# Start-up reordering of the attention phase: constant loads split over separate semaphores, weight halves prepared separately, K-bias matmul order, PE warm-up transposes

A Trainium2 kernel in raw Bass, reviewed for correctness before it was run.

## The reference

~~~python
import numpy as np
import jax
import jax.numpy as jnp
def _softmax(x, axis=-1):
    return jax.nn.softmax(x, axis=axis)
def _gelu(x):
    return jax.nn.gelu(x, approximate=True)
def _silu(x):
    return jax.nn.silu(x)
def _sigmoid(x):
    return jax.nn.sigmoid(x)
def _layernorm(x, axis=-1, eps=1e-05):
    m = jnp.mean(x, axis=axis, keepdims=True)
    v = jnp.var(x, axis=axis, keepdims=True)
    return (x - m) / jnp.sqrt(v + eps)
def _scatter_add(tgt, idx, src, axis=0):
    return tgt.at[idx].add(src)
def _segment_sum(src, seg, n):
    return jax.ops.segment_sum(src, seg, n)
kernel_name = 'mk_seq_postln_d1_jaxref_r4_7e9052'
def setup_inputs(seed: int=0):
    np.random.seed(seed)
    _w = jnp.asarray
    def _L0_attn_setup():
        import jax, jax.numpy as jnp
        import numpy as np
        B, S, D, H = (2, 512, 256, 16)
        DEPTH = D // H
        EPS = 1e-06
        def _split_heads(t):
            b, s, _ = t.shape
            return t.reshape(b, s, H, DEPTH).transpose(0, 2, 1, 3)
        key = jax.random.key(seed)
        ks = jax.random.split(key, 6)
        glorot = lambda k: jax.random.uniform(k, (D, D), jnp.float32, -1.0, 1.0) * np.sqrt(6.0 / (D + D))
        return {'x': jax.random.normal(ks[0], (B, S, D), jnp.float32), 'Wq': glorot(ks[1]), 'bq': jnp.zeros((D,), jnp.float32), 'Wk': glorot(ks[2]), 'bk': jnp.zeros((D,), jnp.float32), 'Wv': glorot(ks[3]), 'bv': jnp.zeros((D,), jnp.float32), 'Wo': glorot(ks[4]), 'bo': jnp.zeros((D,), jnp.float32), 'gamma': jnp.ones((D,), jnp.float32), 'beta': jnp.zeros((D,), jnp.float32)}
    _L0_attn_in = _L0_attn_setup()
    def _L0_ffn_setup():
        import jax, jax.numpy as jnp
        import numpy as np
        BLOCK = 16
        _GRID = jnp.array([0.0, 0.5, 1.0, 1.5, 2.0, 3.0, 4.0, 6.0], dtype=jnp.float32)
        _MID = jnp.array([0.25, 0.75, 1.25, 1.75, 2.5, 3.5, 5.0], dtype=jnp.float32)
        def fp4_quant_dequant(x):
            shape = x.shape
            xb = x.reshape(shape[:-1] + (shape[-1] // BLOCK, BLOCK))
            scale = jnp.max(jnp.abs(xb), axis=-1, keepdims=True) / 6.0
            scale = jnp.maximum(scale, jnp.float32(1e-12))
            xn = xb / scale
            idx = jnp.searchsorted(_MID, jnp.abs(xn))
            q = _GRID[idx] * jnp.sign(xn) * scale
            return q.reshape(shape)
        def fp4_linear(x, w):
            xq = fp4_quant_dequant(x)
            wq = fp4_quant_dequant(w)
            return jnp.einsum('bsk,nk->bsn', xq, wq)
        key = jax.random.key(seed)
        k1, k2, k3, k4 = jax.random.split(key, 4)
        H, I = (256, 704)
        x = jax.random.normal(k1, (4, 1024, H), dtype=jnp.float32)
        w_gate = jax.random.normal(k2, (I, H), dtype=jnp.float32) * 0.02
        w_up = jax.random.normal(k3, (I, H), dtype=jnp.float32) * 0.02
        w_down = jax.random.normal(k4, (H, I), dtype=jnp.float32) * 0.02
        return {'x': x, 'w_gate': w_gate, 'w_up': w_up, 'w_down': w_down}
    _L0_ffn_in = _L0_ffn_setup()
    _d = {'L0_attn_x': _L0_attn_in['x'], 'L0_attn_Wq': _L0_attn_in['Wq'], 'L0_attn_bq': _L0_attn_in['bq'], 'L0_attn_Wk': _L0_attn_in['Wk'], 'L0_attn_bk': _L0_attn_in['bk'], 'L0_attn_Wv': _L0_attn_in['Wv'], 'L0_attn_bv': _L0_attn_in['bv'], 'L0_attn_Wo': _L0_attn_in['Wo'], 'L0_attn_bo': _L0_attn_in['bo'], 'L0_attn_gamma': _L0_attn_in['gamma'], 'L0_attn_beta': _L0_attn_in['beta'], 'L0_ffn_w_gate': _L0_ffn_in['w_gate'], 'L0_ffn_w_up': _L0_ffn_in['w_up'], 'L0_ffn_w_down': _L0_ffn_in['w_down']}
    _x0 = _d['L0_attn_x']
    _d['L0_attn_x'] = jax.random.normal(jax.random.fold_in(jax.random.key(seed), 1), (8, 1024, 256), dtype=_x0.dtype)
    del _x0
    return _d
def reference(L0_attn_x, L0_attn_Wq, L0_attn_bq, L0_attn_Wk, L0_attn_bk, L0_attn_Wv, L0_attn_bv, L0_attn_Wo, L0_attn_bo, L0_attn_gamma, L0_attn_beta, L0_ffn_w_gate, L0_ffn_w_up, L0_ffn_w_down):
    def _L0_attn_ref(x, Wq, bq, Wk, bk, Wv, bv, Wo, bo, gamma, beta):
        import jax, jax.numpy as jnp
        import numpy as np
        B, S, D, H = (2, 512, 256, 16)
        DEPTH = D // H
        EPS = 1e-06
        def _split_heads(t):
            b, s, _ = t.shape
            return t.reshape(b, s, H, DEPTH).transpose(0, 2, 1, 3)
        b, s, d = x.shape
        q = _split_heads(x @ Wq + bq)
        k = _split_heads(x @ Wk + bk)
        v = _split_heads(x @ Wv + bv)
        q = jax.nn.elu(q) + 1.0
        k = jax.nn.elu(k) + 1.0
        k = k / jnp.sqrt(jnp.sum(k * k, axis=-1, keepdims=True) + EPS)
        scores = jnp.einsum('bhqd,bhkd->bhqk', q, k)
        attn = jnp.einsum('bhqk,bhkd->bhqd', scores, v)
        attn = attn.transpose(0, 2, 1, 3).reshape(b, s, d)
        out = attn @ Wo + bo
        y = x + out
        mu = jnp.mean(y, axis=-1, keepdims=True)
        var = jnp.mean(jnp.square(y - mu), axis=-1, keepdims=True)
        return (y - mu) / jnp.sqrt(var + EPS) * gamma + beta
    def _L0_ffn_ref(x, w_gate, w_up, w_down):
        import jax, jax.numpy as jnp
        import numpy as np
        BLOCK = 16
        _GRID = jnp.array([0.0, 0.5, 1.0, 1.5, 2.0, 3.0, 4.0, 6.0], dtype=jnp.float32)
        _MID = jnp.array([0.25, 0.75, 1.25, 1.75, 2.5, 3.5, 5.0], dtype=jnp.float32)
        def fp4_quant_dequant(x):
            shape = x.shape
            xb = x.reshape(shape[:-1] + (shape[-1] // BLOCK, BLOCK))
            scale = jnp.max(jnp.abs(xb), axis=-1, keepdims=True) / 6.0
            scale = jnp.maximum(scale, jnp.float32(1e-12))
            xn = xb / scale
            idx = jnp.searchsorted(_MID, jnp.abs(xn))
            q = _GRID[idx] * jnp.sign(xn) * scale
            return q.reshape(shape)
        def fp4_linear(x, w):
            xq = fp4_quant_dequant(x)
            wq = fp4_quant_dequant(w)
            return jnp.einsum('bsk,nk->bsn', xq, wq)
        gate = fp4_linear(x, w_gate)
        y = fp4_linear(x, w_up)
        h = jax.nn.silu(gate) * y
        return fp4_linear(h, w_down)
    x = L0_attn_x
    x = _layernorm(x + _L0_attn_ref(x, L0_attn_Wq, L0_attn_bq, L0_attn_Wk, L0_attn_bk, L0_attn_Wv, L0_attn_bv, L0_attn_Wo, L0_attn_bo, L0_attn_gamma, L0_attn_beta), axis=-1)
    x = _layernorm(x + _L0_ffn_ref(x, L0_ffn_w_gate, L0_ffn_w_up, L0_ffn_w_down), axis=-1)
    return x
_drawn_inputs = setup_inputs
def setup_inputs(seed=0):
    import zlib
    import numpy as np
    out = dict(_drawn_inputs(seed))
    spreads = {'L0_attn_bq': (0.0, 0.603),
     'L0_attn_bk': (0.0, 0.8),
     'L0_attn_bv': (0.0, 0.1),
     'L0_attn_bo': (0.0, 0.8),
     'L0_attn_gamma': (1.0, 0.2),
     'L0_attn_beta': (0.0, 0.1)}
    factors = {}
    for name, (base, spread) in spreads.items():
        noise = np.random.default_rng([zlib.crc32(name.encode()), seed]).standard_normal(out[name].shape)
        drawn = base * np.exp(spread * noise) if base else spread * noise
        out[name] = jnp.asarray(drawn.astype(out[name].dtype))
    for name, factor in factors.items():
        out[name] = (out[name] * factor).astype(out[name].dtype)
    return out
~~~

## The kernel before

This version passed the check below.

Parts that the change does not touch are left out, as marked.

~~~python
from contextlib import ExitStack
import concourse.bass as bass
from concourse import mybir
F32 = mybir.dt.float32
F32R = mybir.dt.float32r
F16 = mybir.dt.float16
BF16 = mybir.dt.bfloat16
U16 = mybir.dt.uint16
ALU = mybir.AluOpType
ACT = mybir.ActivationFunctionType
AX = mybir.AxisListType
P = 128
BLK = 16
HD = 16
EPS_K = 1e-6
EPS_LN = 1e-5
SCALE_MIN = 1e-12
NUDGE = 1.0 + 2.0 ** -21
F16_ONE = 2.0 ** -14
ROUND_HALF = 256.0
ROUND_MASK = 0xFE00
def after(eng, sem, count):
    if count > 0:
        eng.wait_ge(sem, count)
def build(nc, x, Wq, bq, Wk, bk, Wv, bv, Wo, bo, gamma, beta, w_gate, w_up, w_down, out):
    B, S, D = x.shape
    I = w_gate.shape[0]
    KT = D // P
    TPB = S // P
    T = B * TPB
    NP = T // 2
    PPB = TPB // 2
    LAG = 4
    VW = D + I
    VB, VC = VW // BLK, 8
    XC = D // P
    HC = VC - XC
    G0, G1 = 512, I - 512
    RW, RN = 64, VW // 64
    XR = D // RW
# ... lines 41 to 43 left out
    x_plus = nc.dram_tensor("x_plus_scratch", (NP, P, 4 * D), F32, kind="Internal").ap()
    with ExitStack() as ctx:
        def sb(name, shape, dt=F32):
            return ctx.enter_context(nc.sbuf_tensor(name, shape, dt))
        def sem(name):
            return ctx.enter_context(nc.semaphore(name))
# ... lines 50 to 75 left out
        ARENA = 10200
# ... lines 77 to 105 left out
        NW = 2 * I * D // P + D * I // P
# ... lines 107 to 113 left out
        NB = NW // BLK
# ... lines 115 to 122 left out
        def lines(a):
            return a.rearrange("p (r c) -> p r c", c=RW)
        xT_hi, xT_lo = (a[:, :].rearrange("p (k n) -> p k n", k=KT) for a in (actT_hi, actT_lo))
        vT_hi, vT_lo = (a[:, :].rearrange("p (s c n) -> p s c n", s=2, c=VC) for a in (actT_hi, actT_lo))
        def f32(a):
            return a.bitcast(F32)
        ps = ctx.enter_context(nc.psum_tensor("banks", [P, 8, 512], F32))
        X_BANK, KV_ACC, KV_BANK, Q_BANK = 0, 1, 2, 6
        G_BANK, U_BANK, GU_BANK, T_BANK, AT_BANK, DN_BANK = 6, 7, 0, 4, 2, (3, 1)
        wk_in, wv_in, wq_in, wffn_in, consts_in, rows_in = (
            sem(n) for n in ("wk_in", "wv_in", "wq_in", "wffn_in", "consts_in", "rows_in"))
        consts_set, small_set, cols_set, mask_s = sem("consts_set"), sem("small_set"), sem("cols_set"), sem("mask")
        watt_hi, watt_lo = sem("watt_hi"), sem("watt_lo")
        rows_zero, rows_st_s, rows_hi_s, rows_lo_s, rows_s = sem("rows_zero"), sem("rows_whole"), sem("rows_hi"), sem("rows_lo"), sem("rows_done")
        w_amax, w_nudged, w_scale_s, w_scaled, w_f16, w_half, w_rounded, w_deq = (
            sem(n) for n in ("w_amax", "w_nudged", "w_scales", "w_scaled", "w_f16", "w_half", "w_rounded", "w_deq"))
        wT_ps, wT_hi, wT_lo = sem("wT_ps"), sem("wT_hi"), sem("wT_lo")
        x_in = [sem(f"x_in{i}") for i in range(PPB)]
        xT_ps, xT_hi_s, xT_lo_s = sem("xT_ps"), sem("xT_hi_done"), sem("xT_lo_done")
        kv_ps, k_exp, k_feat, v_s, k_sq, k_ssq, k_se, k_log, k_seed = (
# ... lines 143 to 159 left out
        GU_TILES = 2 * I // P
        DW = KT * I
        CW = 384
        NCH = NW // CW
        CH = [(c * CW, (c + 1) * CW) for c in range(NCH)]
        WG = []
# ... lines 166 to 173 left out
        WG_STEP = {5 + g if g < 4 else 6 + g: g for g in range(len(WG))}
# ... lines 175 to 180 left out
        def there(t):
            return 0 <= t < T
        def pair(p):
            return 0 <= p < NP
        def joint(n):
# ... lines 186 to 200 left out
        FIRST, LAST = -9, T + 5
        MERGE = NP - 1
        TAIL = 5
        block = ctx.enter_context(nc.Block())
        @block.sync
        def _(sp):
            def load_x(p):
                b, r = p // PPB, p % PPB
                sp.dma_start(xin[:, 2 * r:2 * r + 2, :],
                             x_rows[b * P:(b + 1) * P, 2 * r * D:(2 * r + 2) * D]).then_inc(x_in[r], 16)
            load_x(0)
            sp.dma_start(wkv_st[:, :, 0:D], Wk.rearrange("(k p) n -> p k n", p=P)).then_inc(wk_in, 16)
            sp.dma_start(wkv_st[:, :, D:2 * D], Wv.rearrange("(k p) n -> p k n", p=P)).then_inc(wv_in, 16)
            load_x(1)
            sp.dma_start(wq_st, Wq.rearrange("(k p) n -> p k n", p=P)).then_inc(wq_in, 16)
            load_x(2)
            load_x(3)
            gu = wraw[:, DW:NW].rearrange("p (i d) -> p i d", d=D)
            whole, part = I // P, I % P
            sp.dma_start(wraw[:, 0:DW].rearrange("p (n c) -> p n c", n=KT),
                         w_down.rearrange("(n p) c -> p n c", p=P)).then_inc(wffn_in, 16)
            sp.dma_start(gu[:, 0:whole, :], w_gate[0:whole * P, :].rearrange("(i p) d -> p i d", p=P)).then_inc(wffn_in, 16)
            sp.dma_start(gu[0:part, whole, :], w_gate[whole * P:I, :]).then_inc(wffn_in, 16)
            sp.dma_start(gu[part:P, whole, :], w_up[0:P - part, :]).then_inc(wffn_in, 16)
            sp.dma_start(gu[:, whole + 1:GU_TILES, :],
                         w_up[P - part:I, :].rearrange("(i p) d -> p i d", p=P)).then_inc(wffn_in, 16)
            for p in range(NP):
                sp.wait_ge(xb_s, 2 * p + 2)
                sp.dma_start(x_plus[p], xs[:, p % 2, :, :, :].rearrange("p j k d -> p (j k d)")).then_inc(xs_out[p % 2], 16)
                if p + PPB < NP:
                    sp.wait_ge(xT_ps, p + 1)
                    load_x(p + PPB)
            for i in range(2):
                sp.wait_ge(xs_out[i], 16 * NP // 2)
            for t in range(FIRST, LAST + 2):
                if (t + 9) % 2 == 0 and pair((t + 9) // 2):
                    q = (t + 9) // 2
                    after(sp, w1_s, 2 * q - 2)
                    sp.dma_start(xs[:, q % 2, :, :, :].rearrange("p j k d -> p (j k d)"), x_plus[q]).then_inc(xs_in[q % 2], 16)
                if t % 2 == 0 and pair((t - 8) // 2):
                    r = (t - 8) // 2
                    sp.wait_ge(ob_s, 2 * r + 2)
                    sp.dma_start(out_rows[r // PPB * P:(r // PPB + 1) * P, r % PPB * 2 * D:(r % PPB + 1) * 2 * D],
                                 ob[:, r % 2, :, :].rearrange("p j d -> p (j d)")).then_inc(stored[r % 2], 16)
            for i in range(2):
                sp.wait_ge(stored[i], 16 * NP // 2)
        @block.tensor
        def _(pe):
            def split_product(dst, stat, mov, n, begun=False, shared=False):
                for k in range(n):
                    (sh, sl), (mh, ml) = stat(k), mov(k)
                    nc.tensor.matmul(dst, sl, mh, start=(k == 0 and not begun), stop=False, skip_group_check=shared)
                    nc.tensor.matmul(dst, sh, ml, start=False, stop=False, skip_group_check=shared)
                    last = nc.tensor.matmul(dst, sh, mh, start=False, stop=(k == n - 1), skip_group_check=shared)
                return last
            def x_transpose(p):
                r = p % PPB
                pe.wait_ge(x_in[r], 16 * (p // PPB + 1))
                after(pe, xT_lo_s, p)
                for k in range(KT):
                    for jj in range(2):
                        last = nc.tensor.transpose(ps[:, X_BANK, (2 * k + jj) * P:(2 * k + jj + 1) * P],
                                                   xin[:, 2 * r + jj, k * P:(k + 1) * P], ident[:, :])
                last.then_inc(xT_ps, 1)
            def kv_project(p):
                pe.wait_ge(xT_lo_s, p + 1)
                after(pe, k_feat, p - 1)
                after(pe, v_s, p - 1)
                for jj in range(2):
                    bank = kv_banks(p) + jj
                    c = slice((p % PPB) * 2 * P + jj * P, (p % PPB) * 2 * P + (jj + 1) * P)
                    nc.tensor.matmul(ps[:, bank, 0:D], rows[:, D:], rows[:, 0:D], start=True, stop=False,
                                     skip_group_check=True)
                    last = split_product(ps[:, bank, :], lambda k: (xT_hi[:, k, c], xT_lo[:, k, c]),
                                         lambda k: (wkv_hi[:, k, :], wkv_lo[:, k, :]), KT, begun=True, shared=True)
                last.then_inc(kv_ps, 1)
            def kv_accumulate(p):
                pe.wait_ge(k_hat, p + 1)
                pe.wait_ge(v_s, p + 1)
                if p % PPB == 0:
                    after(pe, kvt_s, p // PPB)
                for jj in range(2):
                    for m in range(KT):
                        c = slice(m * P, (m + 1) * P)
                        last = nc.tensor.matmul(ps[:, KV_ACC, c], vb[:, p % 3, jj, c],
                                                khat[:, p % 2, jj * D + m * P:jj * D + (m + 1) * P],
                                                start=(p % PPB == 0 and jj == 0 and m == 0),
                                                stop=(p % PPB == PPB - 1 and jj == 1), skip_group_check=True)
                last.then_inc(kv_acc, 1)
            def q_project(u):
                g, m = u // KT, u % KT
                pe.wait_ge(xT_lo_s, 2 * g + 2)
                after(pe, q_feat, u - 1)
                if m == 0:
                    after(pe, mo_sb, (u - 6) // 4 + 1 if u >= 6 else 0)
                c = slice((g % 2) * 512, (g % 2 + 1) * 512)
                split_product(ps[:, Q_BANK + m, :],
                              lambda k: (wq_hi[:, k, m * P:(m + 1) * P], wq_lo[:, k, m * P:(m + 1) * P]),
                              lambda k: (xT_hi[:, k, c], xT_lo[:, k, c]), KT).then_inc(q_ps, 1)
            def kv_out(b):
                pe.wait_ge(kvt_s, b + 1)
                pe.wait_ge(q_feat, min(4 * b + 5, NP - 1))
                for m in range(KT):
                    last = nc.tensor.matmul(ps[:, Q_BANK, m * D:(m + 1) * D], kvt[:, m, :], wo_sb[:, m, :],
                                            start=True, stop=True)
                last.then_inc(mo_ps, 1)
            def weights_turn(g):
                pe.wait_ge(w_deq, wg_chunks(g))
                after(pe, wT_lo, g)
                for i, c in enumerate(WG[g][0]):
                    last = nc.tensor.transpose(ps[:, X_BANK, i * P:(i + 1) * P], wraw[:, c:c + P], ident[:, :])
                last.then_inc(wT_ps, 1)
            def first(p):
                if pair(p + 1):
                    if p - 1 in WG_STEP:
                        pe.wait_ge(wT_lo, WG_STEP[p - 1] + 1)
                    x_transpose(p + 1)
                if p == 0:
                    pe.wait_ge(watt_lo, 1)
                    pe.wait_ge(rows_s, 2)
                if pair(p):
                    kv_project(p)
                if p in WG_STEP:
                    pe.wait_ge(xT_lo_s, p + 2)
                    weights_turn(WG_STEP[p])
                if pair(p - 2):
                    kv_accumulate(p - 2)
                if p == 1:
                    pe.wait_ge(watt_lo, 2)
                if pair(p - 1):
                    q_project(p - 1)
                if p >= 6 and (p - 6) % PPB == 0:
                    kv_out((p - 6) // PPB)
            def attend(u):
                pe.wait_ge(mo_sb, u // TPB + 1)
                pe.wait_ge(q_feat, 2 * (u // 4) + 2)
                after(pe, y1_s, u)
                if u == 0:
                    pe.wait_ge(k_feat, MERGE)
                    pe.wait_ge(v_s, MERGE)
                for m in range(KT):
                    last = nc.tensor.matmul(ps[:, AT_BANK, 0:D], resid[:, u, m * P:(m + 1) * P], mo[:, u // TPB, m, :],
                                            start=(m == 0), stop=(m == KT - 1))
                last.then_inc(o_ps, 1)
            def gate_up(t, part):
                s = t % 2
                if part < 2:
                    after(pe, h_s, 2 * t - 1)
                    c = slice(part * I, part * I + G0)
                    split_product(ps[:, (G_BANK, U_BANK)[part], :], lambda k: (vT_hi[:, s, k, :], vT_lo[:, s, k, :]),
                                  lambda k: (wgu_hi[:, k, c], wgu_lo[:, k, c]), KT).then_inc(gu_ps, 1)
                else:
                    after(pe, h_s, 2 * t)
                    tails = [w[:, :, :].rearrange("p k (w c) -> p k w c", w=2)[:, :, :, G0:I] for w in (wgu_hi, wgu_lo)]
                    split_product(ps[:, GU_BANK, 0:2 * G1].rearrange("p (w c) -> p w c", w=2),
                                  lambda k: (vT_hi[:, s, k, :], vT_lo[:, s, k, :]),
                                  lambda k: (tails[0][:, k, :, :], tails[1][:, k, :, :]), KT).then_inc(gu_ps, 1)
            def turn(n):
                c0, c1 = chunks(n)
                pe.wait_ge(deq_s, n + 1)
                after(pe, vT_lo_s, n)
                for c in range(c0, c1):
                    last = nc.tensor.transpose(ps[:, T_BANK + c // 4, (c % 4) * P:(c % 4 + 1) * P],
                                               va[:, n % 2, c * P:(c + 1) * P], ident[:, :])
                last.then_inc(vT_ps, 1)
            def down(t):
                s = (t + LAG) % 2
                after(pe, r3_s, t - 1)
                split_product(ps[:, DN_BANK[t % 2], 0:D],
                              lambda k: (vT_hi[:, s, XC + k, :], vT_lo[:, s, XC + k, :]),
                              lambda k: (wd_hi[:, k, :], wd_lo[:, k, :]), HC).then_inc(dn_ps, 1)
            def step(t):
                if joint(t):
# ... lines 374 to 378 left out
                    if t + 1 < 2:
                        pe.wait_ge(pad_s, 1)
                    turn(t + 1)
                if there(t):
                    gate_up(t, 2)
                if there(t + 9):
                    attend(t + 9)
                if there(t - LAG):
                    down(t - LAG)
            pe.wait_ge(consts_set, 2)
            for p in range(-1, MERGE + TAIL):
                first(p)
                if p >= MERGE:
                    step(FIRST + p - MERGE)
            nc.tensor.drain().then_inc(phase_a, 1)
            for t in range(FIRST + TAIL, LAST + 1):
                step(t)
        @block.scalar
        def _(act):
            act.dma_start(rows_st[:, 0:D], bk.partition_broadcast(2)).then_inc(rows_in, 16)
            act.dma_start(bv_b[:, :], bv.partition_broadcast(P)).then_inc(consts_in, 16)
            act.dma_start(bq_c[:, :], bq.rearrange("(m p) -> p m", p=P), allow_slow_non_contiguous=True).then_inc(consts_in, 16)
            act.dma_start(bo_b[:, :], bo.partition_broadcast(P)).then_inc(consts_in, 16)
            act.dma_start(beta_b[:, :], beta.partition_broadcast(P)).then_inc(consts_in, 16)
            act.dma_start(wo_sb[:, :, :], Wo.rearrange("(k p) n -> p k n", p=P)).then_inc(consts_in, 16)
            act.dma_start(gamma_b[:, :], gamma.partition_broadcast(P)).then_inc(consts_in, 16)
            nc.scalar.preload_act_table_set("natural_log_exp_and_others")
            def x_high(p):
                act.wait_ge(xT_ps, p + 1)
                c = slice((p % PPB) * 2 * P, (p % PPB + 1) * 2 * P)
                nc.scalar.activation(xT_hi[:, :, c], ps[:, X_BANK, :].rearrange("p (k n) -> p k n", k=KT),
                                     ACT.Copy).then_inc(xT_hi_s, 1)
            def w_f16_chunk(c):
                a, b = CH[c]
                act.wait_ge(w_scaled, c + 1)
                nc.scalar.activation(wqn[:, a:b], halves(wy[:, a:b]), ACT.Copy, scale=F16_ONE).then_inc(w_f16, 1)
            def weights_high(g):
                act.wait_ge(wT_ps, g + 1)
                nc.scalar.activation(WG[g][1], wg_view(g), ACT.Copy).then_inc(wT_hi, 1)
            def k_seeds(p):
                act.wait_ge(k_ssq, p + 1)
# ... lines 420 to 424 left out
            def q_maps(u):
                act.wait_ge(q_ps, u + 1)
                after(act, q_e, u)
                m = u % KT
                nc.scalar.activation(qr, ps[:, Q_BANK + m, :], ACT.Relu, bias=bq_neg[:, m:m + 1], scale=-1.0).then_inc(q_r, 1)
                act.wait_ge(q_r, u + 1)
                after(act, q_feat, u - 1)
                nc.scalar.activation(qe[:, u % 2, :], qr, ACT.Exp, scale=-1.0).then_inc(q_e, 1)
            def k_exps(p):
                act.wait_ge(kv_ps, p + 1)
                after(act, k_feat, p)
                b = kv_banks(p)
                nc.scalar.activation(kexp, ps[:, b:b + 2, 0:D], ACT.Exp, bias=mone[:, :]).then_inc(k_exp, 1)
            def k_squares(p):
                act.wait_ge(k_feat, p + 1)
                after(act, k_ssq, p)
                nc.scalar.activation(ksq, kf[:, p % 2, :], ACT.Square).then_inc(k_sq, 1)
            def kv_out_copy(b):
                act.wait_ge(mo_ps, b + 1)
                nc.scalar.activation(mo[:, b, :, :], ps[:, Q_BANK, :].rearrange("p (m d) -> p m d", m=KT),
                                     ACT.Copy).then_inc(mo_sb, 1)
            def first(p):
                if pair(p + 1):
                    x_high(p + 1)
                if p == -1:
                    act.wait_ge(rows_st_s, 1)
                    nc.scalar.activation(rows_hi[:, :], rows_st, ACT.Copy).then_inc(rows_hi_s, 1)
                    act.wait_ge(wk_in, 16)
                    act.wait_ge(wv_in, 16)
                    nc.scalar.activation(wkv_hi[:, :, :], wkv_st, ACT.Copy).then_inc(watt_hi, 1)
                    act.wait_ge(wq_in, 16)
                    nc.scalar.activation(wq_hi[:, :, :], wq_st, ACT.Copy).then_inc(watt_hi, 1)
                    act.wait_ge(cols_set, 2)
                    act.wait_ge(small_set, 4)
                if p >= 7 and (p - 7) % PPB == 0:
                    kv_out_copy((p - 7) // PPB)
                if pair(p - 1):
                    k_seeds(p - 1)
                if pair(p - 2):
                    q_maps(p - 2)
                if pair(p):
                    k_exps(p)
                if p in WG_STEP:
                    weights_high(WG_STEP[p])
                if 0 <= p - 2 < NCH:
                    w_f16_chunk(p - 2)
                if pair(p):
                    k_squares(p)
            def to_f16(n):
                a, b = columns(n)
                act.wait_ge(scaled, n + 1)
                after(act, round_s, n - 1)
                nc.scalar.activation(vqb[:, n % 2, a // RW:b // RW, 0:RW].bitcast(F16), lines(halves(vy[:, n % 2, a:b])),
                                     ACT.Copy, scale=F16_ONE).then_inc(f16_s, 1)
            def add_half(n):
                a, b = columns(n)
                act.wait_ge(f16_s, n + 1)
                q = vqb[:, n % 2, a // RW:b // RW, 0:RW]
                nc.scalar.activation(q, q, ACT.Copy, bias=ROUND_HALF).then_inc(half_s, 1)
            def high(n):
                act.wait_ge(vT_ps, n + 1)
                parts = bank_chunks(n)
                for view, a, b in parts:
                    nc.scalar.activation(vT_hi[:, n % 2, a:b, :], view, ACT.Copy).then_inc(vT_hi_s, 3 - len(parts))
            def silu(t, part):
                act.wait_ge(gu_ps, 3 * t + (1, 3)[part])
                after(act, h_s, 2 * t + part - 1)
                if part == 0:
                    nc.scalar.activation(gact[:, 0:G0], ps[:, G_BANK, :], ACT.Silu).then_inc(g_act, 1)
                else:
                    nc.scalar.activation(gact[:, G0:I], ps[:, GU_BANK, 0:G1], ACT.Silu).then_inc(g_act, 1)
            def ln1_apply(u, t):
                act.wait_ge(root_s, rooted(t))
# ... lines 498 to 535 left out
        def _(dve):
# ... lines 537 to 555 left out
            def w_scales(c):
                g = slice(CH[c][0] // BLK, CH[c][1] // BLK)
                dve.wait_ge(wffn_in, 5 * 16)
                nc.vector.tensor_reduce(wam[:, g], blocks(wraw[:, CH[c][0]:CH[c][1]]), AX.X, ALU.max,
                                        apply_absolute_value=True).then_inc(w_amax, 1)
                dve.wait_ge(w_amax, c + 1)
                scales_of(wam[:, g], wsn[:, g], ws14[:, g], winv[:, g], w_nudged, w_scale_s, c + 1)
            def w_round(c):
                dve.wait_ge(w_f16, c + 1)
                q = wqn[:, CH[c][0]:CH[c][1]].bitcast(U16)
                nc.vector.tensor_scalar(q, q, ROUND_HALF, None, ALU.add).then_inc(w_half, 1)
                dve.wait_ge(w_half, c + 1)
                nc.vector.tensor_scalar(q, q, ROUND_MASK, None, ALU.bitwise_and).then_inc(w_rounded, 1)
            def weights_low(g):
                dve.wait_ge(wT_hi, g + 1)
                nc.vector.tensor_tensor(WG[g][2], wg_view(g), f32(WG[g][1]), ALU.subtract).then_inc(wT_lo, 1)
            def q_features(u):
                g, m = u // KT, u % KT
                dve.wait_ge(q_e, u + 1)
                nc.vector.scalar_tensor_tensor(out=resid[:, 4 * g:4 * g + 4, m * P:(m + 1) * P],
                                               in0=ps[:, Q_BANK + m, :].rearrange("p (j n) -> p j n", n=P),
                                               scalar=bq_one[:, m:m + 1],
                                               in1=qe[:, u % 2, :].rearrange("p (j n) -> p j n", n=P),
                                               op0=ALU.add, op1=ALU.max).then_inc(q_feat, 1)
            def k_features(p):
                dve.wait_ge(k_exp, p + 1)
                after(dve, k_hat, p - 1)
                b = kv_banks(p)
                nc.vector.scalar_tensor_tensor(out=kf[:, p % 2, :].rearrange("p (j c) -> p j c", j=2), in0=kexp, scalar=1.0,
                                               in1=ps[:, b:b + 2, 0:D], op0=ALU.min, op1=ALU.max).then_inc(k_feat, 1)
            def v_bias(p):
                after(dve, kv_acc, p - 2)
                b = kv_banks(p)
                nc.vector.tensor_tensor(vb[:, p % 3, :, :], ps[:, b:b + 2, D:2 * D],
                                        bv_b[:, :].unsqueeze(1).broadcast_to([P, 2, D]), ALU.add).then_inc(v_s, 1)
            def k_sums(p):
                dve.wait_ge(k_sq, p + 1)
                after(dve, k_seed, p - 1)
                after(dve, k_se, p - 1)
                nc.vector.tensor_reduce(ssq[:, p % 2, :], ksq.rearrange("p (g e) -> p g e", e=HD), AX.X,
                                        ALU.add).then_inc(k_ssq, 1)
            def mask_heads(b):
                dve.wait_ge(kv_acc, PPB * (b + 1))
                after(dve, mo_ps, b)
                nc.vector.tensor_tensor(kvt, ps[:, KV_ACC, 0:KT * P].rearrange("p (m d) -> p m d", m=KT),
                                        headmask[:, :].unsqueeze(1).broadcast_to([P, KT, P]), ALU.mult).then_inc(kvt_s, 1)
            def first(p):
                if pair(p + 1):
                    x_low(p + 1)
                if p == -1:
                    dve.wait_ge(rows_hi_s, 1)
                    dve.wait_ge(rows_zero, 1)
                    nc.vector.tensor_tensor(rows[0:2, 0:D], rows_st[:, 0:D], f32(rows_hi[:, 0:D]),
                                            ALU.subtract).then_inc(rows_lo_s, 1)
                    nc.vector.tensor_copy(rows[0:2, D:], f32(rows_hi[:, D:])).then_inc(rows_s, 1)
                    dve.wait_ge(rows_lo_s, 1)
                    nc.vector.tensor_copy(rows[0:1, 0:D], f32(rows_hi[0:1, 0:D])).then_inc(rows_s, 1)
                    for i, (lo, hi, stage) in enumerate(((wkv_lo, wkv_hi, wkv_st), (wq_lo, wq_hi, wq_st))):
                        dve.wait_ge(watt_hi, i + 1)
                        nc.vector.tensor_tensor(lo[:, :, :], stage, f32(hi[:, :, :]), ALU.subtract).then_inc(watt_lo, 1)
                    dve.wait_ge(consts_set, 4)
                if p >= 6 and (p - 6) % PPB == 0:
                    mask_heads((p - 6) // PPB)
                if pair(p - 2):
                    q_features(p - 2)
                if pair(p):
                    k_features(p)
                    v_bias(p)
                if p in WG_STEP:
                    weights_low(WG_STEP[p])
                if 0 <= p < NCH:
                    w_scales(p)
                if 0 <= p - 3 < NCH:
                    w_round(p - 3)
                if pair(p):
                    k_sums(p)
            def amax_x(n):
                dve.wait_ge(x1_s, n + 1)
                after(dve, scale_s, n - 1)
                nc.vector.tensor_reduce(am[:, n % 2, 0:XR, 0:4], resid[:, n, :].rearrange("p (r c e) -> p r c e", c=4, e=BLK),
                                        AX.X, ALU.max, apply_absolute_value=True).then_inc(am_s, 1 if there(n - LAG) else 2)
            def amax_h(n):
                dve.wait_ge(h_s, 2 * (n - LAG) + 2)
                after(dve, scale_s, n - 1)
                nc.vector.tensor_reduce(am[:, n % 2, XR:RN, 0:4],
                                        h[:, n % 2, :].rearrange("p (r c e) -> p r c e", c=4, e=BLK),
                                        AX.X, ALU.max, apply_absolute_value=True).then_inc(am_s, 1 if there(n) else 2)
            def joint_scales(n):
                s = n % 2
# ... lines 645 to 655 left out
            def cut(n):
# ... lines 657 to 659 left out
                nc.vector.tensor_scalar(lines(vqc[:, n % 2, :].bitcast(U16)[:, a:b]), vqb[:, n % 2, a // RW:b // RW, 0:RW],
                                        ROUND_MASK, None, ALU.bitwise_and).then_inc(round_s, 1)
            def low(n):
                parts = bank_chunks(n)
                for i, (view, a, b) in enumerate(parts):
                    dve.wait_ge(vT_hi_s, 2 * n + 1 + i)
                    last = nc.vector.tensor_tensor(vT_lo[:, n % 2, a:b, :], view, f32(vT_hi[:, n % 2, a:b, :]), ALU.subtract)
                last.then_inc(vT_lo_s, 1)
            def gated(t, part):
                dve.wait_ge(g_act, 2 * t + part + 1)
                if part == 0:
                    dve.wait_ge(gu_ps, 3 * t + 2)
                    if there(t - 2):
                        dve.wait_ge(scaled, t + 3)
                    nc.vector.tensor_tensor(h[:, t % 2, 0:G0], gact[:, 0:G0], ps[:, U_BANK, :], ALU.mult).then_inc(h_s, 1)
                else:
                    nc.vector.tensor_tensor(h[:, t % 2, G0:I], gact[:, G0:I], ps[:, GU_BANK, G1:2 * G1],
# ... lines 677 to 690 left out
            def step(t):
# ... lines 692 to 724 left out
                    low(t + 1)
                if there(t):
                    gated(t, 1)
                    amax_h(t + 4)
                if joint(t + 4):
                    joint_scales(t + 4)
            dve.wait_ge(rows_in, 16)
            dve.wait_ge(small_set, 4)
            nc.vector.tensor_scalar(rows_st[:, 0:D], rows_st[:, 0:D], 1.0, None, ALU.add).then_inc(rows_st_s, 1)
            dve.wait_ge(consts_in, 6 * 16)
            nc.vector.tensor_scalar(bq_neg[:, :], bq_c[:, :], -1.0, None, ALU.mult).then_inc(cols_set, 1)
            nc.vector.tensor_scalar(bq_one[:, :], bq_c[:, :], 1.0, None, ALU.add).then_inc(cols_set, 1)
            for p in range(-1, MERGE + TAIL):
                first(p)
                if p >= MERGE:
                    step(FIRST + p - MERGE)
            nc.vector.drain().then_inc(phase_a, 1)
            for t in range(FIRST + TAIL, LAST + 1):
                step(t)
        @block.gpsimd
        def _(pool):
            nc.gpsimd.memset(ident[:, :], 0.0).then_inc(consts_set, 1)
            pool.wait_ge(consts_set, 1)
            nc.gpsimd.affine_select(out=ident[:, :], in_=ident[:, :], compare_op=ALU.not_equal, fill=1.0, base=0,
# ... lines 749 to 758 left out
            def w_scaled_chunk(c):
                a, b = CH[c]
                pool.wait_ge(w_scale_s, c + 1)
                nc.gpsimd.tensor_tensor(blocks(wy[:, a:b]), blocks(wraw[:, a:b]), each(winv[:, a // BLK:b // BLK]),
                                        ALU.mult).then_inc(w_scaled, 1)
            def w_deq_chunk(c):
                a, b = CH[c]
                pool.wait_ge(w_rounded, c + 1)
                pool.wait_ge(w_scaled, c + 1)
                nc.gpsimd.tensor_tensor(blocks(wraw[:, a:b]), blocks(wqn[:, a:b]), each(ws14[:, a // BLK:b // BLK]),
                                        ALU.mult).then_inc(w_deq, 1)
            def k_newton(p):
                s = p % 2
                pool.wait_ge(k_seed, p + 1)
                pool.wait_ge(k_se, p + 1)
                nc.gpsimd.tensor_tensor(na, se[:, s, :], seed[:, s, :], ALU.mult).then_inc(nw_a, 1)
                pool.wait_ge(nw_a, p + 1)
                nc.gpsimd.tensor_tensor(nb, na, seed[:, s, :], ALU.mult).then_inc(nw_b, 1)
                pool.wait_ge(nw_b, p + 1)
                nc.gpsimd.tensor_scalar(ncb, nb, -0.5, 1.5, ALU.mult, ALU.add).then_inc(nw_c, 1)
                pool.wait_ge(nw_c, p + 1)
                after(pool, k_hat, p)
                nc.gpsimd.tensor_tensor(knorm, ncb, seed[:, s, :], ALU.mult).then_inc(k_norm, 1)
            def k_normalise(p):
                pool.wait_ge(k_norm, p + 1)
                pool.wait_ge(k_feat, p + 1)
                after(pool, kv_acc, p - 1)
                nc.gpsimd.tensor_tensor(blocks(khat[:, p % 2, :]), blocks(kf[:, p % 2, :]), each(knorm),
                                        ALU.mult).then_inc(k_hat, 1)
            def x_biases(p):
                r = p % PPB
                pool.wait_ge(x_in[r], 16 * (p // PPB + 1))
                after(pool, xs_out[p % 2], 16 * (p // 2))
                for kind, row in enumerate((bo_b, beta_b)):
                    nc.gpsimd.tensor_tensor(xs[:, p % 2, :, kind, :], xin[:, 2 * r:2 * r + 2, :],
                                            row[:, :].unsqueeze(1).broadcast_to([P, 2, D]), ALU.add).then_inc(xb_s, 1)
            def first(p):
                if pair(p - 1):
                    k_newton(p - 1)
                    k_normalise(p - 1)
                if p == 0:
                    pool.wait_ge(consts_in, 6 * 16)
                if pair(p):
                    x_biases(p)
                if 0 <= p - 1 < NCH:
                    w_scaled_chunk(p - 1)
                if 0 <= p - 3 < NCH:
                    w_deq_chunk(p - 3)
            def roots(t):
                s = t % 2
                pool.wait_ge(agg_s, aggregated(t - 1))
# ... lines 810 to 812 left out
                after(pool, root_s, rooted(t - 1))
                nc.gpsimd.tensor_tensor(ve[:, :], mv[:, s, :, 1], eps_v[:, :], ALU.add).then_inc(ve_s, 1)
                nc.gpsimd.tensor_tensor(nm[:, :], mv[:, s, :, 0], mone[:, :].broadcast_to([P, 3]), ALU.mult).then_inc(nm_s, 1)
                pool.wait_ge(ve_s, rooted(t))
                nc.gpsimd.tensor_tensor(rstd[:, s, :], ve[:, :], mhalf[:, :].broadcast_to([P, 3]), ALU.pow).then_inc(pow_s, 1)
                pool.wait_ge(pow_s, rooted(t))
                pool.wait_ge(nm_s, rooted(t))
                nc.gpsimd.tensor_tensor(nmr[:, s, :], nm[:, :], rstd[:, s, :], ALU.mult).then_inc(root_s, 1)
            def over_scales(n):
                s = n % 2
# ... lines 823 to 827 left out
                if there(n):
                    last = nc.gpsimd.tensor_tensor(blocks(vy[:, s, 0:D]), blocks(resid[:, n, :]), each(inv[:, s, 0:D // BLK]),
                                                   ALU.mult)
                last.then_inc(scaled, 1)
            def ln1_affine(u):
                pool.wait_ge(z1_s, u + 1)
                nc.gpsimd.tensor_tensor(z1[:, u % 2, :], z1[:, u % 2, :], gamma_b[:, :], ALU.mult).then_inc(zg_s, 1)
                pool.wait_ge(zg_s, u + 1)
                pool.wait_ge(xs_in[u // 2 % 2], 16 * (u // 4 + 1))
                after(pool, x1_s, u - 2)
                nc.gpsimd.tensor_tensor(w1[:, u % 3, :], z1[:, u % 2, :], xs[:, u // 2 % 2, u % 2, 1, :],
                                        ALU.add).then_inc(w1_s, 1)
            def dequantise(n):
                a, b = columns(n)
                pool.wait_ge(round_s, n + 1)
                after(pool, vT_ps, n - 1)
                nc.gpsimd.tensor_tensor(blocks(va[:, n % 2, a:b]), blocks(vqc[:, n % 2, :].bitcast(F16)[:, a:b]),
                                        each(s14[:, n % 2, a // BLK:b // BLK]), ALU.mult).then_inc(deq_s, 1)
            def step(t):
                if t > FIRST + 1:
                    roots(t)
                if joint(t + 3):
                    over_scales(t + 3)
                if there(t + 7):
                    ln1_affine(t + 7)
                if joint(t + 2):
                    dequantise(t + 2)
            for p in range(-1, MERGE + TAIL):
                first(p)
# ... lines 857 to 861 left out
_INS = ["L0_attn_x", "L0_attn_Wq", "L0_attn_bq", "L0_attn_Wk", "L0_attn_bk", "L0_attn_Wv", "L0_attn_bv", "L0_attn_Wo",
        "L0_attn_bo", "L0_attn_gamma", "L0_attn_beta", "L0_ffn_w_gate", "L0_ffn_w_up", "L0_ffn_w_down"]
def kernel(**inputs):
# ... lines 865 to 870 left out
    for name in _INS:
        a = _np.ascontiguousarray(inputs[name])
        arrays[f"in_{name}_dram"] = a
        args.append(nc.dram_tensor(f"in_{name}_dram", a.shape, _mybir.dt.from_np(a.dtype), kind="ExternalInput").ap())
    shape = inputs["L0_attn_x"].shape
    args.append(nc.dram_tensor("out_dram", shape, _mybir.dt.float32, kind="ExternalOutput").ap())
# ... lines 877 to 880 left out
~~~

## The change

The change shortens the time before the first K/V projection. The single constants semaphore becomes several, so a consumer no longer waits for all the constants, and four loads move to the sync queue. Wk and Wv are split into high and low parts separately, and Wq preparation moves to trip 0. The bias matmul now ends the K/V accumulation instead of opening it, dummy transposes keep TensorE busy early, and the K squares and sums run ahead of the FFN weight chunk work (`w_f16_chunk` on ACT, `w_scales` and `w_round` on DVE).

~~~diff
--- before.py
+++ after.py
@@ -128,10 +128,10 @@
             return a.bitcast(F32)
         ps = ctx.enter_context(nc.psum_tensor("banks", [P, 8, 512], F32))
         X_BANK, KV_ACC, KV_BANK, Q_BANK = 0, 1, 2, 6
         G_BANK, U_BANK, GU_BANK, T_BANK, AT_BANK, DN_BANK = 6, 7, 0, 4, 2, (3, 1)
-        wk_in, wv_in, wq_in, wffn_in, consts_in, rows_in = (
-            sem(n) for n in ("wk_in", "wv_in", "wq_in", "wffn_in", "consts_in", "rows_in"))
+        wk_in, wv_in, wq_in, wffn_in, rows_in, bv_in, bq_in, xb_in, late_in = (
+            sem(n) for n in ("wk_in", "wv_in", "wq_in", "wffn_in", "rows_in", "bv_in", "bq_in", "xb_in", "late_in"))
         consts_set, small_set, cols_set, mask_s = sem("consts_set"), sem("small_set"), sem("cols_set"), sem("mask")
         watt_hi, watt_lo = sem("watt_hi"), sem("watt_lo")
         rows_zero, rows_st_s, rows_hi_s, rows_lo_s, rows_s = sem("rows_zero"), sem("rows_whole"), sem("rows_hi"), sem("rows_lo"), sem("rows_done")
         w_amax, w_nudged, w_scale_s, w_scaled, w_f16, w_half, w_rounded, w_deq = (
@@ -212,10 +212,14 @@
             sp.dma_start(wkv_st[:, :, 0:D], Wk.rearrange("(k p) n -> p k n", p=P)).then_inc(wk_in, 16)
             sp.dma_start(wkv_st[:, :, D:2 * D], Wv.rearrange("(k p) n -> p k n", p=P)).then_inc(wv_in, 16)
             load_x(1)
             sp.dma_start(wq_st, Wq.rearrange("(k p) n -> p k n", p=P)).then_inc(wq_in, 16)
+            sp.dma_start(bo_b[:, :], bo.partition_broadcast(P)).then_inc(xb_in, 16)
+            sp.dma_start(beta_b[:, :], beta.partition_broadcast(P)).then_inc(xb_in, 16)
             load_x(2)
             load_x(3)
+            sp.dma_start(wo_sb[:, :, :], Wo.rearrange("(k p) n -> p k n", p=P)).then_inc(late_in, 16)
+            sp.dma_start(gamma_b[:, :], gamma.partition_broadcast(P)).then_inc(late_in, 16)
             gu = wraw[:, DW:NW].rearrange("p (i d) -> p i d", d=D)
             whole, part = I // P, I % P
             sp.dma_start(wraw[:, 0:DW].rearrange("p (n c) -> p n c", n=KT),
                          w_down.rearrange("(n p) c -> p n c", p=P)).then_inc(wffn_in, 16)
@@ -245,14 +249,14 @@
             for i in range(2):
                 sp.wait_ge(stored[i], 16 * NP // 2)
         @block.tensor
         def _(pe):
-            def split_product(dst, stat, mov, n, begun=False, shared=False):
+            def split_product(dst, stat, mov, n, ended=True, shared=False):
                 for k in range(n):
                     (sh, sl), (mh, ml) = stat(k), mov(k)
-                    nc.tensor.matmul(dst, sl, mh, start=(k == 0 and not begun), stop=False, skip_group_check=shared)
+                    nc.tensor.matmul(dst, sl, mh, start=(k == 0), stop=False, skip_group_check=shared)
                     nc.tensor.matmul(dst, sh, ml, start=False, stop=False, skip_group_check=shared)
-                    last = nc.tensor.matmul(dst, sh, mh, start=False, stop=(k == n - 1), skip_group_check=shared)
+                    last = nc.tensor.matmul(dst, sh, mh, start=False, stop=(ended and k == n - 1), skip_group_check=shared)
                 return last
             def x_transpose(p):
                 r = p % PPB
                 pe.wait_ge(x_in[r], 16 * (p // PPB + 1))
@@ -268,12 +272,12 @@
                 after(pe, v_s, p - 1)
                 for jj in range(2):
                     bank = kv_banks(p) + jj
                     c = slice((p % PPB) * 2 * P + jj * P, (p % PPB) * 2 * P + (jj + 1) * P)
-                    nc.tensor.matmul(ps[:, bank, 0:D], rows[:, D:], rows[:, 0:D], start=True, stop=False,
-                                     skip_group_check=True)
-                    last = split_product(ps[:, bank, :], lambda k: (xT_hi[:, k, c], xT_lo[:, k, c]),
-                                         lambda k: (wkv_hi[:, k, :], wkv_lo[:, k, :]), KT, begun=True, shared=True)
+                    split_product(ps[:, bank, :], lambda k: (xT_hi[:, k, c], xT_lo[:, k, c]),
+                                  lambda k: (wkv_hi[:, k, :], wkv_lo[:, k, :]), KT, ended=False, shared=True)
+                    last = nc.tensor.matmul(ps[:, bank, 0:D], rows[:, D:], rows[:, 0:D], start=False, stop=True,
+                                            skip_group_check=True)
                 last.then_inc(kv_ps, 1)
             def kv_accumulate(p):
                 pe.wait_ge(k_hat, p + 1)
                 pe.wait_ge(v_s, p + 1)
@@ -297,8 +301,10 @@
                 split_product(ps[:, Q_BANK + m, :],
                               lambda k: (wq_hi[:, k, m * P:(m + 1) * P], wq_lo[:, k, m * P:(m + 1) * P]),
                               lambda k: (xT_hi[:, k, c], xT_lo[:, k, c]), KT).then_inc(q_ps, 1)
             def kv_out(b):
+                if b == 0:
+                    pe.wait_ge(late_in, 2 * 16)
                 pe.wait_ge(kvt_s, b + 1)
                 pe.wait_ge(q_feat, min(4 * b + 5, NP - 1))
                 for m in range(KT):
                     last = nc.tensor.matmul(ps[:, Q_BANK, m * D:(m + 1) * D], kvt[:, m, :], wo_sb[:, m, :],
@@ -314,10 +320,12 @@
                 if pair(p + 1):
                     if p - 1 in WG_STEP:
                         pe.wait_ge(wT_lo, WG_STEP[p - 1] + 1)
                     x_transpose(p + 1)
+                if p == -1:
+                    warm_up(6)
                 if p == 0:
-                    pe.wait_ge(watt_lo, 1)
+                    pe.wait_ge(watt_lo, 2)
                     pe.wait_ge(rows_s, 2)
                 if pair(p):
                     kv_project(p)
                 if p in WG_STEP:
@@ -325,9 +333,9 @@
                     weights_turn(WG_STEP[p])
                 if pair(p - 2):
                     kv_accumulate(p - 2)
                 if p == 1:
-                    pe.wait_ge(watt_lo, 2)
+                    pe.wait_ge(watt_lo, 3)
                 if pair(p - 1):
                     q_project(p - 1)
                 if p >= 6 and (p - 6) % PPB == 0:
                     kv_out((p - 6) // PPB)
@@ -384,9 +392,13 @@
                 if there(t + 9):
                     attend(t + 9)
                 if there(t - LAG):
                     down(t - LAG)
+            def warm_up(n):
+                for i in range(n):
+                    nc.tensor.transpose(ps[:, Q_BANK + 1, i % 4 * P:(i % 4 + 1) * P], ident[:, :], ident[:, :])
             pe.wait_ge(consts_set, 2)
+            warm_up(10)
             for p in range(-1, MERGE + TAIL):
                 first(p)
                 if p >= MERGE:
                     step(FIRST + p - MERGE)
@@ -395,14 +407,10 @@
                 step(t)
         @block.scalar
         def _(act):
             act.dma_start(rows_st[:, 0:D], bk.partition_broadcast(2)).then_inc(rows_in, 16)
-            act.dma_start(bv_b[:, :], bv.partition_broadcast(P)).then_inc(consts_in, 16)
-            act.dma_start(bq_c[:, :], bq.rearrange("(m p) -> p m", p=P), allow_slow_non_contiguous=True).then_inc(consts_in, 16)
-            act.dma_start(bo_b[:, :], bo.partition_broadcast(P)).then_inc(consts_in, 16)
-            act.dma_start(beta_b[:, :], beta.partition_broadcast(P)).then_inc(consts_in, 16)
-            act.dma_start(wo_sb[:, :, :], Wo.rearrange("(k p) n -> p k n", p=P)).then_inc(consts_in, 16)
-            act.dma_start(gamma_b[:, :], gamma.partition_broadcast(P)).then_inc(consts_in, 16)
+            act.dma_start(bv_b[:, :], bv.partition_broadcast(P)).then_inc(bv_in, 16)
+            act.dma_start(bq_c[:, :], bq.rearrange("(m p) -> p m", p=P), allow_slow_non_contiguous=True).then_inc(bq_in, 16)
             nc.scalar.preload_act_table_set("natural_log_exp_and_others")
             def x_high(p):
                 act.wait_ge(xT_ps, p + 1)
                 c = slice((p % PPB) * 2 * P, (p % PPB + 1) * 2 * P)
@@ -443,20 +451,24 @@
                 act.wait_ge(mo_ps, b + 1)
                 nc.scalar.activation(mo[:, b, :, :], ps[:, Q_BANK, :].rearrange("p (m d) -> p m d", m=KT),
                                      ACT.Copy).then_inc(mo_sb, 1)
             def first(p):
+                if p == -1:
+                    act.wait_ge(rows_st_s, 1)
+                    nc.scalar.activation(rows_hi[:, :], rows_st, ACT.Copy).then_inc(rows_hi_s, 1)
                 if pair(p + 1):
                     x_high(p + 1)
                 if p == -1:
-                    act.wait_ge(rows_st_s, 1)
-                    nc.scalar.activation(rows_hi[:, :], rows_st, ACT.Copy).then_inc(rows_hi_s, 1)
                     act.wait_ge(wk_in, 16)
+                    nc.scalar.activation(wkv_hi[:, :, 0:D], wkv_st[:, :, 0:D], ACT.Copy).then_inc(watt_hi, 1)
                     act.wait_ge(wv_in, 16)
-                    nc.scalar.activation(wkv_hi[:, :, :], wkv_st, ACT.Copy).then_inc(watt_hi, 1)
+                    nc.scalar.activation(wkv_hi[:, :, D:2 * D], wkv_st[:, :, D:2 * D], ACT.Copy).then_inc(watt_hi, 1)
+                    act.wait_ge(small_set, 4)
+                if p == 0:
                     act.wait_ge(wq_in, 16)
                     nc.scalar.activation(wq_hi[:, :, :], wq_st, ACT.Copy).then_inc(watt_hi, 1)
+                if p == 2:
                     act.wait_ge(cols_set, 2)
-                    act.wait_ge(small_set, 4)
                 if p >= 7 and (p - 7) % PPB == 0:
                     kv_out_copy((p - 7) // PPB)
                 if pair(p - 1):
                     k_seeds(p - 1)
@@ -465,12 +477,12 @@
                 if pair(p):
                     k_exps(p)
                 if p in WG_STEP:
                     weights_high(WG_STEP[p])
+                if pair(p):
+                    k_squares(p)
                 if 0 <= p - 2 < NCH:
                     w_f16_chunk(p - 2)
-                if pair(p):
-                    k_squares(p)
             def to_f16(n):
                 a, b = columns(n)
                 act.wait_ge(scaled, n + 1)
                 after(act, round_s, n - 1)
@@ -599,21 +611,31 @@
                 after(dve, mo_ps, b)
                 nc.vector.tensor_tensor(kvt, ps[:, KV_ACC, 0:KT * P].rearrange("p (m d) -> p m d", m=KT),
                                         headmask[:, :].unsqueeze(1).broadcast_to([P, KT, P]), ALU.mult).then_inc(kvt_s, 1)
             def first(p):
-                if pair(p + 1):
-                    x_low(p + 1)
                 if p == -1:
                     dve.wait_ge(rows_hi_s, 1)
                     dve.wait_ge(rows_zero, 1)
                     nc.vector.tensor_tensor(rows[0:2, 0:D], rows_st[:, 0:D], f32(rows_hi[:, 0:D]),
                                             ALU.subtract).then_inc(rows_lo_s, 1)
                     nc.vector.tensor_copy(rows[0:2, D:], f32(rows_hi[:, D:])).then_inc(rows_s, 1)
                     dve.wait_ge(rows_lo_s, 1)
                     nc.vector.tensor_copy(rows[0:1, 0:D], f32(rows_hi[0:1, 0:D])).then_inc(rows_s, 1)
-                    for i, (lo, hi, stage) in enumerate(((wkv_lo, wkv_hi, wkv_st), (wq_lo, wq_hi, wq_st))):
+                if pair(p + 1):
+                    x_low(p + 1)
+                if p == -1:
+                    for i, c in enumerate((slice(0, D), slice(D, 2 * D))):
                         dve.wait_ge(watt_hi, i + 1)
-                        nc.vector.tensor_tensor(lo[:, :, :], stage, f32(hi[:, :, :]), ALU.subtract).then_inc(watt_lo, 1)
+                        nc.vector.tensor_tensor(wkv_lo[:, :, c], wkv_st[:, :, c], f32(wkv_hi[:, :, c]),
+                                                ALU.subtract).then_inc(watt_lo, 1)
+                if p == 0:
+                    dve.wait_ge(watt_hi, 3)
+                    nc.vector.tensor_tensor(wq_lo[:, :, :], wq_st, f32(wq_hi[:, :, :]), ALU.subtract).then_inc(watt_lo, 1)
+                    dve.wait_ge(bq_in, 16)
+                    nc.vector.tensor_scalar(bq_neg[:, :], bq_c[:, :], -1.0, None, ALU.mult).then_inc(cols_set, 1)
+                    nc.vector.tensor_scalar(bq_one[:, :], bq_c[:, :], 1.0, None, ALU.add).then_inc(cols_set, 1)
+                    dve.wait_ge(bv_in, 16)
+                if p == 6:
                     dve.wait_ge(consts_set, 4)
                 if p >= 6 and (p - 6) % PPB == 0:
                     mask_heads((p - 6) // PPB)
                 if pair(p - 2):
@@ -622,14 +644,14 @@
                     k_features(p)
                     v_bias(p)
                 if p in WG_STEP:
                     weights_low(WG_STEP[p])
+                if pair(p):
+                    k_sums(p)
                 if 0 <= p < NCH:
                     w_scales(p)
                 if 0 <= p - 3 < NCH:
                     w_round(p - 3)
-                if pair(p):
-                    k_sums(p)
             def amax_x(n):
                 dve.wait_ge(x1_s, n + 1)
                 after(dve, scale_s, n - 1)
                 nc.vector.tensor_reduce(am[:, n % 2, 0:XR, 0:4], resid[:, n, :].rearrange("p (r c e) -> p r c e", c=4, e=BLK),
@@ -730,11 +752,8 @@
                     joint_scales(t + 4)
             dve.wait_ge(rows_in, 16)
             dve.wait_ge(small_set, 4)
             nc.vector.tensor_scalar(rows_st[:, 0:D], rows_st[:, 0:D], 1.0, None, ALU.add).then_inc(rows_st_s, 1)
-            dve.wait_ge(consts_in, 6 * 16)
-            nc.vector.tensor_scalar(bq_neg[:, :], bq_c[:, :], -1.0, None, ALU.mult).then_inc(cols_set, 1)
-            nc.vector.tensor_scalar(bq_one[:, :], bq_c[:, :], 1.0, None, ALU.add).then_inc(cols_set, 1)
             for p in range(-1, MERGE + TAIL):
                 first(p)
                 if p >= MERGE:
                     step(FIRST + p - MERGE)
@@ -796,9 +815,9 @@
                 if pair(p - 1):
                     k_newton(p - 1)
                     k_normalise(p - 1)
                 if p == 0:
-                    pool.wait_ge(consts_in, 6 * 16)
+                    pool.wait_ge(xb_in, 2 * 16)
                 if pair(p):
                     x_biases(p)
                 if 0 <= p - 1 < NCH:
                     w_scaled_chunk(p - 1)
@@ -843,8 +862,10 @@
                 after(pool, vT_ps, n - 1)
                 nc.gpsimd.tensor_tensor(blocks(va[:, n % 2, a:b]), blocks(vqc[:, n % 2, :].bitcast(F16)[:, a:b]),
                                         each(s14[:, n % 2, a // BLK:b // BLK]), ALU.mult).then_inc(deq_s, 1)
             def step(t):
+                if t == FIRST + 2:
+                    pool.wait_ge(late_in, 2 * 16)
                 if t > FIRST + 1:
                     roots(t)
                 if joint(t + 3):
                     over_scales(t + 3)
~~~

## The check

The check is the build for the chip, then a run in the instruction-level simulator with its race detector on. The run must end, and the outputs must be finite and agree with the reference within bounds. The ways it can end:

A. it passes
B. a data race: two accesses to the same memory (SBUF, PSUM or DRAM) that nothing orders, a PSUM bank conflict among them
C. a semaphore race: a wait that different increments can meet, or an increment or clear that is not ordered with a wait and can change what the wait sees
D. deadlock or hang: instructions wait on each other for ever, whether the build finds the cycle, the simulator stops, or the run times out
E. NaN or inf turns up in an output or on the way
F. wrong values: finite, but they differ from the reference by more than the check allows
G. a read of memory that was never written or still holds another tile's data, or an access out of bounds
H. the build refuses the kernel: no space, an operand or instruction that the hardware rules do not allow, or a check of the builder such as low-precision accumulation
I. the chip stops the program with an error

## The review, before the run

**K/V accumulation (highest risk).** `split_product` now opens the bank with `start=(k == 0)` over all 512 columns.
- The Trainium skill's PSUM page says this clears the written-bits of the whole 2 KiB bank and overwrites. The bias matmul then has `start=False` on `0:D`, where the bits are set, so it adds.
- Columns `D:2*D` never see `stop=True`. The same page says `last_mm` has no effect, and every matmul here passes `skip_group_check`.
- `kv_ps` rides on the bias matmul of `jj=1`, the last PE instruction of the pair. The first bank already relied on PE order before the change.
- `rows` is covered by `pe.wait_ge(rows_s, 2)` before trip 0.

**Weight halves.** ACT raises `watt_hi` to 1 (K), 2 (V) and 3 (Wq); DVE raises `watt_lo` likewise.
- PE waits for 2 before `kv_project(0)` and for 3 before `q_project(0)`. Each semaphore has one engine incrementing it, in order.
- ACT reads the K half while the Wv load may still be landing, but the columns are disjoint. The passing version already ran `x_high(p+1)` beside PE reads of interleaved `xT_hi` columns, so interleaved disjoint ranges are accepted.

**Later life of `wq_st`.** It is now read in trip 0, and its layout is not shown, so reuse of its bytes matters.
- `kexp` follows only `watt_lo >= 2`, but before the change it was equally unordered with the Wq subtraction.
- `ksq` follows that subtraction through `k_feat`.
- `qr` and `qe` follow through `q_ps` and `watt_lo >= 3`. Pool's `wy` follows through `w_scale_s`, raised later in DVE's trip 0.

**Constants.**
- `bo_b` and `beta_b`: two loads give 32, and Pool waits for `2 * 16` before `x_biases(0)`.
- `wo_sb` and `gamma_b`: two loads give 32. PE waits in `kv_out(0)`. Pool waits at `t == FIRST + 2 = -7`, the first step with `there(t + 7)`.
- `bv_b` is awaited on DVE before `v_bias(0)`.
- `bq_c` is awaited before both column ops. ACT waits `cols_set >= 2` at trip 2, just before `q_maps(0)`. DVE's own later read of `bq_one` is ordered through `q_e`.
- `headmask`: `consts_set >= 4` now sits at trip 6, directly before the first `mask_heads`. No visible earlier DVE work reads it.
- `mone`: ACT still waits `small_set >= 4` before `k_exps(0)`.

**Warm-up.** The transposes write bank 7 after `consts_set >= 2`, so `ident` is complete. No other engine touches bank 7 until `q_project(1)` in trip 2, which opens with `start=True`. Repeated writes come from one engine, in program order. `warm_up` is defined before its first call.

**Deadlock.**
- Trip -1: DVE waits `rows_hi_s`, ACT waits `rows_st_s`, and DVE raises `rows_st_s` before its loop, so there is no cycle. `x_high(0)` needs only `x_transpose(0)`.
- Trip 0: ACT's `x_high(1)` needs `x_transpose(1)`, which needs `x_low(0)`, finished in trip -1.
- `k_sums(p)` now precedes `w_scales(p)` and `w_round(p-3)`. It needs `k_squares(p)`, which follows `weights_high`. That group's chunks already had to be dequantised before DVE's `weights_low` in the same trip, ahead of `w_round(p-3)`.
- ACT's `w_f16_chunk(p-2)` needs DVE trip p-2 and Pool trip p-1.

**Buffers under the reorder.** `ksq` is held by `after(act, k_ssq, p)`. `wqn` and `wraw` chunks keep their own semaphores. The K/V banks are still released by `k_feat` and `v_s` counts.

**Numerics.** Only the order of one fp32 addition changes. An FP4 bin may flip now and then, as with any rounding change.

The place deserving least trust is the K/V group, whose V columns are read without a stop. Next is the unseen layout behind `wq_st`.

Chances: A 87%, B 5%, C 1%, D 2%, E 0.5%, F 1.5%, G 1%, H 1.5%, I 0.5%.

Forecast: A.

## The result

The version passed the check. It also gave the right result on a Trainium2 chip.

## Which parts matter

Each of these was run through the same check:

- the change without its part at lines 447 to 472 (from `if pair(p + 1):`) of the kernel before: deadlocked ("DeadlockException: Deadlock detected! / simulate(): machine quiescent with 44 timeline(s) still parked — deadlock: /   core 0 I-10887: parked on SemWait { wait: SyncWait { sync_type: semaphore, id: 146, ant_name: Some("k_seed"), wait_mode: sem_ge_imm, wait_value: Some(1), wait_reg: None }, receive_overhead_ns: 8 }")

## Why

**ACT and DVE at start-up.** This is the only place a run decides. With the ACT part put back as it was (from `if pair(p + 1):` at line 447 to line 472), the check ended in a deadlock.

Take that mixed version in code order. ACT in trip -1 runs `x_high(0)`, the `rows_hi` copy, one copy of all of `wkv_hi` and one of `wq_hi`. That makes two increments of `watt_hi`. It then reaches `act.wait_ge(cols_set, 2)`, still in trip -1. `x_high(1)` stands after it, at the top of trip 0.

DVE in its changed form passes trip -1, where it needs `watt_hi` only up to 2. Trip 0 begins with `x_low(1)`, then `dve.wait_ge(watt_hi, 3)`, and only then the two `tensor_scalar` calls that raise `cols_set`. ACT therefore waits for an increment that stands behind DVE's wait. DVE's wait needs a third `watt_hi` that this ACT never makes. That missing increment alone would hold DVE for ever, so this run does not isolate the place of the `cols_set` wait. The body of `x_low` is left out, but the deadlock does not depend on it.

The tool names a wait on `k_seed` at 1, without its engine. By the code that fits `k_newton(0)` in Pool's trip 1. It is a consequence: `k_seeds(0)` sits in ACT's trip 1, which ACT never reaches.

The full change avoids this. ACT makes three `watt_hi` increments, K and V in trip -1 and Wq in trip 0. It waits for `cols_set` only under `if p == 2:`. DVE raises it in trip 0, after a `watt_hi` that ACT issues right behind `x_high(1)`. The omitted part also contains the move of `k_squares` before `w_f16_chunk`. By the code that order alone closes no cycle, but it was not run separately.

**K/V accumulation.** `start=(k == 0)` now covers the whole bank, and the bias adds into `0:D` with `start=False`. By the skill's PSUM page, the first matmul sets the written-bits, so the bias accumulates. Had the bias kept `start=True` while placed last, it would have overwritten the K projection (not run). `kv_ps` sits on the last bias matmul, so it follows both banks in PE order.

**Weight readiness.** `pe.wait_ge(watt_lo, 2)` precedes `kv_project(0)`, and `pe.wait_ge(watt_lo, 3)` precedes `q_project(0)`. Leaving the old counts 1 and 2 would have let PE start with the V half, and later Wq, unfinished (not run).

**Split constants.** Each semaphore is awaited at its full count: `xb_in` and `late_in` at `2 * 16`, `bv_in` and `bq_in` at 16. Waiting for 16 on a two-load semaphore would not show that both loads had landed (not run). Pool's `late_in` wait is at step -7, the first step with `there(t + 7)`, and PE's is in `kv_out(0)`.

**Warm-up.** The transposes write bank 7 after `consts_set` reaches 2. The next visible use of that bank is `q_project(1)` in trip 2, on the same engine and with a fresh `start`.

**Not settled.** No run isolates the PSUM order, the semaphore split, the warm-up or the DVE reorder. The layout behind `wq_st` and the bodies of `x_low` and `kv_banks` are left out. Nothing shown says whether the kernel became faster.

## On a chip

A simulator pass leaves open whether the chip, with its own timing, agrees on the bank group whose V columns get no closing flag. The skill's PSUM page says that flag has no observable effect on trn2, and the stated result says that this version gave the right result on a Trainium2 chip. Nothing shown says how many runs that was, or tells of any gain in time.

## The review in hindsight

The forecast was right. Two steps decided it: following `start` and `stop` through the reordered bias matmul, and counting `watt_hi` and `watt_lo` to 3, with `watt_lo` set against PE's two waits.

The deadlock section had a real gap. It says "ACT's `x_high(1)` needs `x_transpose(1)`, which needs `x_low(0)`, finished in trip -1". For trip 0 it follows the activation path and stops there. Two new edges that touch trip 0 are missing from that section: DVE's `dve.wait_ge(watt_hi, 3)` against ACT's Wq copy, and DVE's `cols_set` increments against ACT's wait. The review mentions the second only as a data dependency: "ACT waits `cols_set >= 2` at trip 2, just before `q_maps(0)`".

That wait had to leave trip -1 once DVE's increments moved to trip 0. By the code, leaving it there would close a cycle with `dve.wait_ge(watt_hi, 3)` even with the third increment in place (not run alone). The run with the ACT part left out deadlocked, but it also lacked that third increment, so it does not show this by itself. Listing, for each moved increment, every wait on it with its trip would have shown the dependence by reading. The conclusion would have stayed the same.

The review's least-trusted places, the unfinished V columns and the layout behind `wq_st`, caused no failure.

## What to carry to other kernels

When increments move to a later trip on one engine, list every wait on that semaphore and check that each one moved far enough that its engine can still produce what the incrementing engine needs first. When one step is split into several, recount the increments against every absolute wait value. A deadlock message may name a wait well downstream, so trace back to the engine that stopped earliest. When a contribution moves from the front of a PSUM accumulation to the end, check that `start` moved to the new first matmul, that the moved one no longer carries it, and which columns and quadrants its clearing reaches.
